# A change to a kernel

A Trainium2 kernel in raw Bass. Each change is traced through the code before it is run; then its result is given, and at the end why.

## The inputs

From the reference program:

~~~python
kernel_name = 'mk_gnn_preln_d4_gnn_r8_f17e12'
~~~

The reference program's inputs, by name, type and shape:

~~~text
x: float32 [256, 768]
src: int32 [4352]
dst: int32 [4352]
edge_type_3: int32 [4352]
edge_type_4: int32 [4352]
L0_gnn_query_embs: float32 [8, 64, 768]
L0_gnn_W_rel1: float32 [3, 768, 768]
L0_gnn_W_root1: float32 [768, 768]
L0_gnn_b1: float32 [768]
L0_gnn_W_rel2: float32 [3, 768, 768]
L0_gnn_W_root2: float32 [768, 768]
L0_gnn_b2: float32 [768]
L0_gnn_Wg: float32 [768, 1536]
L0_gnn_bg: float32 [768]
L0_gnn_Wq: float32 [768, 1536]
L0_gnn_bq: float32 [768]
L1_gnn_W1: float32 [4, 768, 768]
L1_gnn_root1: float32 [768, 768]
L1_gnn_b1: float32 [768]
L1_gnn_W2: float32 [4, 768, 768]
L1_gnn_root2: float32 [768, 768]
L1_gnn_b2: float32 [768]
L1_gnn_W3: float32 [4, 768, 768]
L1_gnn_root3: float32 [768, 768]
L1_gnn_b3: float32 [768]
L2_gnn_W1: float32 [768, 256]
L2_gnn_a_src1: float32 [4, 64]
L2_gnn_a_dst1: float32 [4, 64]
L2_gnn_b1: float32 [256]
L2_gnn_W2: float32 [256, 256]
L2_gnn_a_src2: float32 [1, 256]
L2_gnn_a_dst2: float32 [1, 256]
L2_gnn_b2: float32 [256]
L2_gnn_Wm1: float32 [256, 256]
L2_gnn_bm1: float32 [256]
L2_gnn_Wm2: float32 [256, 768]
L2_gnn_bm2: float32 [768]
L3_gnn_W1: float32 [768, 768]
L3_gnn_a_src1: float32 [8, 96]
L3_gnn_a_dst1: float32 [8, 96]
L3_gnn_b1: float32 [768]
L3_gnn_W2: float32 [768, 768]
L3_gnn_a_src2: float32 [1, 768]
L3_gnn_a_dst2: float32 [1, 768]
L3_gnn_b2: float32 [768]
~~~

## The kernel

This version passes the check below. Parts that the changes do not touch are left out, as marked.

~~~python
from contextlib import ExitStack
import concourse.bass as bass
from concourse import mybir
P = 128
N = 256
NT = N // P
F = 768
KC = F // P
FH = F // 2
E = 4352
EC = E // P
B, L = 8, 64
NB = N // B
LH = L // 2
R3, R4 = 3, 4
PACK = 4608.0
MID = 2048.0
ROUND = 1.5 * 2.0 ** 23
ZU = 2
FOLDED = [s % 5 in (1, 3) for s in range(KC * B)]
STEPS = KC * B
NU = 33
NEG = -1.0e30
EPS = 1e-5
SLOPE = 0.2
F32, F32R, BF16 = mybir.dt.float32, mybir.dt.float32r, mybir.dt.bfloat16
I32, I16 = mybir.dt.int32, mybir.dt.int16
ALU, ACT, AX = mybir.AluOpType, mybir.ActivationFunctionType, mybir.AxisListType
C_IOTA, C_P, C_P64, C_P32 = 0, N, N + 1, N + 2
C_ALL = N + 3
SLOTS = 8
PSLOTS = 3
SELK = 8
BIAS_ROWS = 4
GAT = [(4, 64, 0, 256, 0), (1, 256, 512, 768, 256), (8, 96, 1024, 1792, 768), (1, 768, 2560, 3328, 1536)]
GB_M1, GB_M2 = 512, 2304
PROJ = [(6, 256, 0, 30), (2, 256, 1536, 30), (2, 256, 2048, 30), (2, 768, 2560, 30), (6, 768, 0, 31), (6, 768, 0, 32)]
PTILE = [0, 3, 4, 5, 6, 9, 12]
class Chain:
    def __init__(self, eng, sem):
        self.eng, self.sem, self.n = eng, sem, 0
    def step(self, ins):
        self.n += 1
        ins.then_inc(self.sem, 1)
        self.eng.wait_ge(self.sem, self.n)
def build(nc, x, ei, qT, consts, brows, gbias, gavec, W, out):
    ctx = ExitStack()
    with ctx:
# ... lines 49 to 53 left out
        def sb(name, shape, dt, off=None):
            size = 1
            for s in shape[1:]:
                size *= s
            size *= {F32: 4, F32R: 4, I32: 4, BF16: 2, I16: 2}[dt]
            o = place(size) if off is None else off
            return nc.alloc_sbuf_tensor_at(name, shape, dt, offset=o)
        def sem(name):
            return ctx.enter_context(nc.semaphore(name))
        ps = ctx.enter_context(nc.psum_tensor("ps", [P, 8, 512], F32))
# ... lines 64 to 69 left out
        H = sb("h", [P, NT, F], F32)
# ... lines 71 to 77 left out
        X = sb("x", [P, NT, F], F32)
        ident = sb("ident", [P, P], F32)
        ones = sb("ones", [P, P], F32R)
        onesf = sb("ones_f", [8, P], F32)
        SELn = sb("sel_node", [P, 2, 1024], F32R)
        SELl = sb("sel_query", [P, 2, 512], F32R)
        selb = sb("sel_row", [P, SELK, P], F32R)
# ... lines 85 to 87 left out
        z_off = place(36864)
        HG = sb("hg", [P, B // 2, F], F32R, z_off)
        QG = sb("qg", [P, B, F], F32R, z_off + 4 * F * B // 2)
        g_off = place(24576)
        small = sb("small", [P, 128], F32)
# ... lines 93 to 99 left out
        OH = sb("onehot_src", [P, SLOTS, N], BF16, g_off)
        V = sb("onehot_dst", [P, SLOTS, 3 * N], BF16, g_off + 2 * SLOTS * N)
# ... lines 102 to 108 left out
        PR = sb("prod", [P, PSLOTS, 2048], F32, g_off)
        alpha = sb("alpha", [P, NT, F], F32, g_off + 12288)
        tq = sb("tanh_q", [P, NT, F], F32, g_off + 18432)
        A4 = sb("a4", [P, NT, R4, N], F32R, z_off)
        hau = sb("h_aug", [P, 1568], F32, z_off)
        ald_sb = sb("ald_t", [8, N], F32, z_off + 6400)
        av = sb("a_vec", [P, 4096], F32, z_off + 8192)
        cnt = sb("count", [P, 2, NT, N], F32, z_off + 24576)
        neg = sb("masked", [P, 2, NT, N], F32, z_off + 28672)
        gb = sb("g_bias", [P, 3072], F32, q_off)
        zb = sb("attn", [P, 2, 2048], F32, g_off)
        gtmp = sb("gat_tmp", [P, 2048], F32, g_off + 16384)
        blkS = sb("blk_s", [8, 2048], F32, g_off)
        blkM = sb("blk_m", [8, 2048], F32, g_off + 8192)
        blkD = sb("blk_d", [8, 2048], F32, g_off + 16384)
        gout = sb("g_out", [P, NT, F], F32, y_off + 6144)
        elu_t = sb("elu_t", [P, NT, F], F32, g_off)
        s_const, s_edge, s_x, s_q, s_bias = (sem(n) for n in ("s_const", "s_edge", "s_x", "s_q", "s_bias"))
# ... lines 127 to 129 left out
        s_chain = sem("s_chain")
# ... lines 131 to 145 left out
        s_x2, s_res, s_gv = sem("s_x2"), sem("s_res"), sem("s_gv")
        s_cntT, s_cnt = sem("s_cntT"), sem("s_cnt")
        p_H, p_t, p_hi, p_lo, p_out, p_ev = (sem(n) for n in ("p_H", "p_t", "p_hi", "p_lo", "p_out", "p_ev"))
        g_h, g_al, g_alT, g_blkS, g_ms, g_m, g_mT, g_blk, g_bc, g_zz, g_lk, g_sub, g_rl, g_ex, g_p, g_o, g_el, g_ex2 = (
            sem(n) for n in ("g_h", "g_al", "g_alT", "g_blkS", "g_ms", "g_m", "g_mT", "g_blk", "g_bc", "g_zz",
                             "g_lk", "g_sub", "g_rl", "g_ex", "g_p", "g_o", "g_el", "g_ex2"))
        s_fin, s_store = sem("s_fin"), sem("s_store")
        block = ctx.enter_context(nc.Block())
        def nodes(ap):
            return ap.rearrange("(t p) f -> p t f", p=P)
        def two_banks(nt):
            return ps[:, 2 * nt:2 * nt + 2, 0:FH]
        def halves(ap):
            return ap.rearrange("p (h f) -> p h f", h=2)
        def tile3(j):
            return ps[:, 4 + j, :].rearrange("p (k n) -> p k n", k=2)
        def wait_out(eng, group, t, U):
            if t == 0:
                eng.wait_ge(s_out, group + 1)
            else:
                eng.wait_ge(s_used, 3 * U + 3)
        @block.sync
        def _(sp):
            def load_slab(U, j):
                sp.dma_start(Wr[:, j, :], W[U, :, j, :] if isinstance(U, int)
                             else W[bass.DynSlice(U, 1), :, j, :].rearrange("o p f -> p (o f)")).then_inc(s_raw[j], 16)
            sp.dma_start(const_in[:], consts).then_inc(s_const, 16)
            sp.dma_start(bias_in[:], brows).then_inc(s_bias, 16)
            for j in range(3):
                load_slab(0, j)
            with sp.Fori(1, NU) as U:
                for j in range(3):
                    sp.wait_ge(s_wlo, 3 * U + (j - 2))
                    load_slab(U, j)
            sp.wait_ge(s_fin, 2)
            sp.dma_start(nodes(out), X[:]).then_inc(s_store, 16)
            sp.wait_ge(s_store, 16)
        @block.gpsimd
        def _(pool):
            ch = Chain(pool, s_pchain)
            def w_lo(U):
                for j in range(3):
                    w_lo_slab(U, j)
            def w_lo_slab(U, j):
                pool.wait_ge(s_whi, 3 * U + (j + 1))
                pool.tensor_tensor(Wl[:, j, :], Wr[:, j, :], Wh[:, j, :], ALU.subtract).then_inc(s_wlo, 1)
            def rstd(n):
                pool.wait_ge(s_var, n + 1)
                pool.tensor_tensor(small[:, 48:50], small[:, 44:46], mhalf[:], ALU.pow).then_inc(s_rstd, 1)
            pool.memset(onesf[:], 1.0)
            pool.memset(off_l[:], MID / P)
            pool.memset(off_r[:], -PACK)
            pool.memset(mhalf[:], -0.5).then_inc(s_off, 1)
            pool.wait_ge(s_const, 16)
            def equal(out_, count, rest_, col):
                return pool.tensor_scalar(out_, count.broadcast_to(rest_), const_in[:, col:col + 1], None, ALU.is_equal)
# ... lines 202 to 204 left out
            equal(selb[:], num[:, 0:SELK].unsqueeze(2), [P, SELK, P], C_P32)
            pool.tensor_scalar(ident[:], num, const_in[:, C_P:C_P + 1], None, ALU.is_equal).then_inc(s_cst, 1)
            w_lo(0)
            rstd(0)
# ... lines 209 to 216 left out
            with pool.Fori(0, 2) as i:
                for v in range(1, 6):
                    w_lo(7 * i + (1 + v))
                for f in range(KC):
                    for b in range(B):
# ... lines 222 to 224 left out
                        if f in (3, 5) and b == 2:
                            w_lo_slab(7 * i + 8, (f - 3) // 2)
                        pool.wait_ge(s_mul, ZU * (STEPS * i + (st + 1)))
                        sums = PR[:, st % PSLOTS, 0:1024]
                        ins = pool.tensor_tensor(sums, sums, PR[:, st % PSLOTS, 1024:2048], ALU.add)
                        if FOLDED[st]:
                            ins.then_inc(s_fold, 1)
                            pool.wait_ge(s_fold, sum(FOLDED) * i + sum(FOLDED[:st + 1]))
                            s3 = sums.rearrange("p (n l) -> p n l", l=LH)
                            ins = pool.tensor_tensor(s3[:, :, 0:LH // 2], s3[:, :, 0:LH // 2], s3[:, :, LH // 2:LH], ALU.add)
                        ins.then_inc(s_add, 1)
                w_lo_slab(7 * i + 8, 2)
            pool.wait_ge(s_tr, 2)
            pool.tensor_copy(A4[:], A4i[:]).then_inc(s_a4, 1)
            rstd(1)
            with pool.Fori(0, 3) as i:
                for v in range(5):
                    w_lo(5 * i + (16 + v))
            rstd(2)
            w_lo(31)
            rstd(3)
            w_lo(32)
        @block.scalar
        def _(act):
            ch = Chain(act, s_achain)
            def copy(o, i):
                return act.activation(o, i, ACT.Copy)
            def w_hi_slab(U, j, first=False):
                act.wait_ge(s_raw[j], 16 * U + 16)
                if not first:
                    act.wait_ge(s_used, 3 * U + (j - 2))
                copy(Wh[:, j, :], Wr[:, j, :]).then_inc(s_whi, 1)
            def w_hi(U, first=False):
                for j in range(3):
                    w_hi_slab(U, j, first)
# ... lines 260 to 266 left out
            def relu_norm(n, h_sem):
                act.wait_ge(s_norm, 2 * n + 2)
                for t in range(NT):
                    act.activation(H[:, t, :], H[:, t, :], ACT.Relu).then_inc(h_sem, 1)
            def h_hi(n):
                act.wait_ge(s_H, n)
# ... lines 273 to 364 left out
            def proj_hi(q):
                for j in range(PTILE[q + 1] - PTILE[q]):
                    act.wait_ge(p_t, PTILE[q] + j + 1)
                    copy(YTh[:, 0, 2 * j:2 * j + 2, :], tile3(j)).then_inc(p_hi, 1)
            def gat(g, q):
                hn, c, _, _, _ = GAT[g]
                hv = hau[:, 0:NT * hn * (c + 1)].rearrange("p (t h c) -> p t h c", t=NT, h=hn)
                for t in range(NT):
                    act.wait_ge(p_out, 2 * q + t + 1)
                    if hn * c == F:
                        src = two_banks(t)
                        if hn == 1:
                            dst = halves(hv[:, t, 0, 0:c])
                            copy(dst, src).then_inc(g_h, 1)
                        else:
                            for u in range(2):
                                ins = copy(hv[:, t, 4 * u:4 * u + 4, 0:c],
                                           ps[:, 2 * t + u, 0:FH].rearrange("p (h c) -> p h c", c=c))
                            ins.then_inc(g_h, 1)
                    else:
                        copy(hv[:, t, :, 0:c], ps[:, 2 * t, 0:hn * c].rearrange("p (h c) -> p h c", c=c)).then_inc(g_h, 1)
                w = hn * N
                for t in range(NT):
                    act.wait_ge(g_sub, 2 * g + t + 1)
                    act.activation(zb[:, t, 0:w], zb[:, t, 0:w], ACT.Relu, scale=-1.0).then_inc(g_rl, 1)
                    act.wait_ge(g_rl, 2 * g + t + 1)
                    act.activation(zb[:, t, 0:w], zb[:, t, 0:w], ACT.Exp, scale=-1.0).then_inc(g_ex, 1)
            proj_hi(0)
            gat(0, 0)
            proj_hi(1)
# ... lines 395 to 402 left out
            w_hi(32, first=True)
            act.wait_ge(g_el, 2)
            act.activation(elu_t[:], elu_t[:], ACT.Exp).then_inc(g_ex2, 1)
            proj_hi(5)
            gat(3, 5)
        @block.tensor
        def _(pe):
# ... lines 410 to 505 left out
            with pe.Fori(0, 2) as i:
                T = 15 * i
                U = 7 * i + 1
# ... lines 509 to 582 left out
            def layer1(i, last):
                T = 15 * i + 30
                U = 5 * i + 15
                pe.wait_ge(s_H, 2 * i + 12)
                transposed(H, s_yt)
                if last:
                    pe.wait_ge(s_cnt, 1)
                    for t in range(NT):
                        for u in range(NT):
                            ins = pe.transpose(ps[:, 7, t * N + u * P:t * N + (u + 1) * P],
                                               cnt[:, 1, u, t * P:(t + 1) * P], ident[:])
                    ins.then_inc(s_cntT, 1)
                else:
                    pe.wait_ge(s_a4, 1)
                pe.wait_ge(s_h, 2 * i + 8)
                aggregate(A4, 0, T)
                for v in range(5):
                    last_unit[0] = v == 4
                    product(U + v, v % 2, T + 3 * v, ((3, 0) if last else (2, i)) if v == 0 else None)
                    if v < 3:
                        aggregate(A4, v + 1, T + 3 * (v + 1))
                last_unit[0] = False
# ... lines 605 to 623 left out
                        if k == chunks - 1:
                            mm.then_inc(p_out, 1)
            def gat(g):
                hn, c, _, _, _ = GAT[g]
                pe.wait_ge(g_al, g + 1)
                for k, c0 in ((0, 0), (1, hn)):
                    for t in range(NT):
                        ins = pe.transpose(ps[0:hn, 4, k * N + t * P:k * N + (t + 1) * P],
                                           small[:, 64 + t * 16 + c0:64 + t * 16 + c0 + hn], ident[:])
                ins.then_inc(g_alT, 1)
                w = hn * N
                pieces = [(o, min(512, w - o)) for o in range(0, w, 512)]
                pe.wait_ge(g_blkS, g + 1)
                for o, n in pieces:
                    ins = pe.matmul(ps[:, 4 + o // 512, 0:n], onesf[0:hn, :], blkS[0:hn, o:o + n], start=True, stop=True)
                ins.then_inc(g_ms, 1)
                pe.wait_ge(g_m, g + 1)
                for t in range(NT):
                    ins = pe.transpose(ps[0:hn, 4, t * P:(t + 1) * P], small[:, 96 + t * 8:96 + t * 8 + hn], ident[:])
                ins.then_inc(g_mT, 1)
                pe.wait_ge(g_blk, g + 1)
                pe.wait_ge(g_h, 2 * g + 2)
                for o, n in pieces:
                    pe.matmul(ps[:, o // 512, 0:n], onesf[0:hn, :], blkM[0:hn, o:o + n], start=True, stop=True)
                for o, n in pieces:
                    ins = pe.matmul(ps[:, 4 + o // 512, 0:n], onesf[0:hn, :], blkD[0:hn, o:o + n], start=True, stop=True)
                ins.then_inc(g_bc, 1)
                pe.wait_ge(g_p, 2 * g + 2)
                hv = hau[:, 0:NT * hn * (c + 1)].rearrange("p (t h c) -> p t h c", t=NT, h=hn)
                for d in range(NT):
                    if c == F:
                        todo = [(ps[:, 2 * d + u, 0:FH + u], 0, u * FH, (u + 1) * FH + u) for u in range(2)]
                    else:
                        per = max(1, hn // 2)
                        todo = [(ps[:, 2 * d + h // per, (h % per) * (c + 1):(h % per + 1) * (c + 1)], h, 0, c + 1)
                                for h in range(hn)]
                    for o, h, c0, c1 in todo:
                        for t in range(NT):
                            ins = pe.matmul(o, zb[:, t, h * N + d * P:h * N + (d + 1) * P], hv[:, t, h, c0:c1],
                                            start=(t == 0), stop=(t == 1))
                    ins.then_inc(g_o, 1)
            project(0)
            gat(0)
# ... lines 667 to 675 left out
        def _(dve):
            ch = Chain(dve, s_chain)
            TT = dve.tensor_tensor
            def norm_stats(src):
                for t in range(NT):
                    for h in range(2):
                        ins = dve.bn_stats(small[:, 12 * t + 6 * h:12 * t + 6 * h + 6], src[:, t, h * FH:(h + 1) * FH])
                ch.step(ins)
                for t in range(NT):
                    ins = dve.bn_aggr(small[:, 24 + 2 * t:26 + 2 * t],
                                      small[:, 12 * t:12 * t + 12])
                ch.step(ins)
                mv = small[:, 24:28].rearrange("p (t s) -> p t s", t=NT)
                dve.tensor_scalar(small[:, 44:46], mv[:, :, 1], EPS, None, ALU.add).then_inc(s_var, 1)
            def norm_apply(src, n):
                dve.wait_ge(s_rstd, n + 1)
                for t in range(NT):
                    dve.tensor_scalar(H[:, t, :], src[:, t, :], small[:, 24 + 2 * t:25 + 2 * t], small[:, 48 + t:49 + t],
                                      ALU.subtract, ALU.mult).then_inc(s_norm, 1)
            def h_lo(n):
                for t in range(NT):
                    dve.wait_ge(s_hhi, n + (t + 1))
                    TT(Hl[:, t, :], H[:, t, :], Hh[:, t, :], ALU.subtract).then_inc(s_h, 1)
# ... lines 699 to 792 left out
            with dve.Fori(0, 2) as i:
                T = 15 * i
# ... lines 795 to 833 left out
                for t in range(NT):
                    dve.wait_ge(s_tanh, 2 * i + (t + 1))
                    TT(tq[:, t, :], tq[:, t, :], H[:, t, :], ALU.subtract).then_inc(s_gate1, 1)
                for t in range(NT):
                    dve.wait_ge(s_gate1, 2 * i + (t + 1))
                    dve.wait_ge(s_alpha, 2 * i + (t + 1))
                    TT(tq[:, t, :], tq[:, t, :], alpha[:, t, :], ALU.mult).then_inc(s_gate2, 1)
                for t in range(NT):
                    dve.wait_ge(s_gate2, 2 * i + (t + 1))
# ... lines 843 to 848 left out
            def layer1(i):
                T = 15 * i + 30
                yt_root(T)
                for v in range(1, 5):
                    if not isinstance(i, int) or v != 2:
                        pass
                    else:
                        attention_counts()
                    yt_relation(T + 3 * v, v % 2, deg4, v - 1, 2 * R3 + (R4 * i + v))
            def attention_counts():
                dve.wait_ge(s_cntT, 1)
                cT = ps[:, 7, :].rearrange("p (t n) -> p t n", t=NT)
                ch.step(dve.tensor_copy(neg[:, 0, :, :], cT))
                for t in range(NT):
                    ins = TT(neg[:, 0, t, t * P:(t + 1) * P], neg[:, 0, t, t * P:(t + 1) * P], ident[:], ALU.add)
                ch.step(ins)
                dve.tensor_scalar(neg[:, 1, :, :], cT, 0.0, NEG, ALU.is_equal, ALU.mult)
                ch.step(dve.tensor_scalar(neg[:, 0, :, :], neg[:, 0, :, :], 0.0, NEG, ALU.is_equal, ALU.mult))
            with dve.Fori(0, 2) as i:
                layer1(i)
                h_lo(2 * i + 8)
# ... lines 870 to 877 left out
            for t in range(NT):
                wait_out(dve, 11, t, 29)
                TT(halves(X[:, t, :]), halves(X[:, t, :]), two_banks(t), ALU.add).then_inc(s_res, 1)
            dve.wait_ge(s_res, 2)
            norm_stats(X)
            norm_apply(X, 2)
            dve.wait_ge(s_gv, 32)
            def proj_lo(q):
                for j in range(PTILE[q + 1] - PTILE[q]):
                    dve.wait_ge(p_hi, PTILE[q] + j + 1)
                    TT(YTl[:, 0, 2 * j:2 * j + 2, :], tile3(j), YTh[:, 0, 2 * j:2 * j + 2, :],
                       ALU.subtract).then_inc(p_lo, 1)
            def gat(g, self_loop):
                hn, c, o_s, o_d, o_b = GAT[g]
                hc, w = hn * c, hn * N
                hv = hau[:, 0:NT * hn * (c + 1)].rearrange("p (t h c) -> p t h c", t=NT, h=hn)
                dve.wait_ge(g_h, 2 * g + 2)
                ch.step(dve.memset(hv[:, :, :, c:c + 1], 1.0))
                for t in range(NT):
                    for k, o in ((0, o_s), (1, o_d)):
                        tv = gtmp[:, 0:hc].rearrange("p (h c) -> p h c", h=hn)
                        ch.step(TT(tv, hv[:, t, :, 0:c], av[:, o:o + hc].rearrange("p (h c) -> p h c", h=hn), ALU.mult))
                        ins = dve.tensor_reduce(small[:, 64 + 16 * t + k * hn:64 + 16 * t + k * hn + hn], tv,
                                                AX.X, ALU.add)
                        if (t, k) == (NT - 1, 1):
                            ins.then_inc(g_al, 1)
                            dve.wait_ge(g_al, g + 1)
                        else:
                            ch.step(ins)
                dve.wait_ge(g_alT, g + 1)
                mask = ident[0:hn, 0:hn].unsqueeze(2).broadcast_to([hn, hn, N])
                def blocks(dst, rows):
                    return TT(dst[0:hn, 0:w].rearrange("p (h n) -> p h n", h=hn),
                              rows.unsqueeze(1).broadcast_to([hn, hn, N]), mask, ALU.mult)
                ch.step(dve.tensor_copy(ald_sb[0:hn, :], ps[0:hn, 4, N:2 * N]))
                blocks(blkS, ps[0:hn, 4, 0:N]).then_inc(g_blkS, 1)
                dve.wait_ge(g_ms, g + 1)
                nb_ = (w + 511) // 512
                for t in range(NT):
                    srcs = ps[:, 4:4 + nb_, 0:min(512, w)]
                    if hn > 1:
                        a = srcs.rearrange("p b (h n) -> p (b h) n", n=N)
                    else:
                        a = srcs
                    tv = gtmp[:, 0:w].rearrange("p (h n) -> p h n", h=hn)
                    ch.step(TT(tv, a, neg[:, self_loop, t, :].unsqueeze(1).broadcast_to([P, hn, N]), ALU.add))
                    ch.step(dve.tensor_reduce(small[:, 96 + 8 * t:96 + 8 * t + hn], tv, AX.X, ALU.max))
                mx = small[:, 96:112].rearrange("p (t h) -> p t h", t=NT)[:, :, 0:hn]
                ald = small[:, 64:96].rearrange("p (t h) -> p t h", t=NT)[:, :, hn:2 * hn]
                ch.step(TT(mx, mx, ald, ALU.add))
                dve.scalar_tensor_tensor(out=mx, in0=mx, scalar=SLOPE, in1=mx, op0=ALU.mult, op1=ALU.max).then_inc(g_m, 1)
                dve.wait_ge(g_mT, g + 1)
                blocks(blkD, ald_sb[0:hn, :])
                blocks(blkM, ps[0:hn, 4, 0:N]).then_inc(g_blk, 1)
                dve.wait_ge(g_bc, g + 1)
                for t in range(NT):
                    zt = zb[:, t, 0:w]
                    z3 = zt.rearrange("p (h n) -> p h n", h=hn)
                    pd = ps[:, 4:4 + nb_, 0:min(512, w)]
                    pm = ps[:, 0:nb_, 0:min(512, w)]
                    if hn > 1:
                        pd = pd.rearrange("p b (h n) -> p (b h) n", n=N)
                    als = small[:, 64 + 16 * t:64 + 16 * t + hn].unsqueeze(2).broadcast_to([P, hn, N])
                    ch.step(TT(z3, pd, als, ALU.add))
                    ch.step(dve.scalar_tensor_tensor(out=zt, in0=zt, scalar=SLOPE, in1=zt, op0=ALU.mult, op1=ALU.max))
                    TT(zt.rearrange("p (b n) -> p b n", b=nb_), zt.rearrange("p (b n) -> p b n", b=nb_), pm,
                       ALU.subtract).then_inc(g_sub, 1)
                for t in range(NT):
                    z3 = zb[:, t, 0:w].rearrange("p (h n) -> p h n", h=hn)
                    dve.wait_ge(g_ex, 2 * g + t + 1)
                    TT(z3, z3, cnt[:, self_loop, t, :].unsqueeze(1).broadcast_to([P, hn, N]), ALU.mult).then_inc(g_p, 1)
                for t in range(NT):
                    dve.wait_ge(g_o, 2 * g + t + 1)
                    rd = small[:, 52:52 + hn]
                    if c == F:
                        ch.step(dve.tensor_scalar(rd, ps[:, 2 * t + 1, FH:FH + 1], 1e-16, None, ALU.add))
                        ch.step(dve.reciprocal(rd, rd))
                        ch.step(dve.tensor_scalar(halves(gout[:, t, :]), two_banks(t), rd, None, ALU.mult))
                    else:
                        per = max(1, hn // 2)
                        nbk = 1 if hn == 1 else 2
                        for u in range(nbk):
                            pv = ps[:, 2 * t + u, 0:per * (c + 1)].rearrange("p (h c) -> p h c", h=per)
                            r_ = small[:, 52 + u * per:52 + (u + 1) * per]
                            ch.step(dve.tensor_scalar(r_, pv[:, :, c], 1e-16, None, ALU.add))
                            ch.step(dve.reciprocal(r_, r_))
                            ch.step(TT(gout[:, t, u * per * c:(u + 1) * per * c].rearrange("p (h c) -> p h c", h=per),
                                       pv[:, :, 0:c], r_.unsqueeze(2).broadcast_to([P, per, c]), ALU.mult))
                    ch.step(TT(gout[:, t, 0:hc], gout[:, t, 0:hc], gb[:, o_b:o_b + hc], ALU.add))
            def relu_to_h(hc):
                for t in range(NT):
                    dve.tensor_scalar(H[:, t, 0:hc], gout[:, t, 0:hc], 0.0, None, ALU.max).then_inc(p_H, 1)
            proj_lo(0)
            gat(0, 0)
            relu_to_h(256)
            proj_lo(1)
            gat(1, 0)
            relu_to_h(256)
            proj_lo(2)
            for t in range(NT):
# ... lines 978 to 980 left out
            proj_lo(3)
            for t in range(NT):
                dve.wait_ge(p_out, 6 + t + 1)
                ch.step(TT(halves(gout[:, t, :]), two_banks(t), halves(gb[:, GB_M2:GB_M2 + F]), ALU.add))
            ch.step(TT(X[:], X[:], gout[:], ALU.add))
            norm_stats(X)
            norm_apply(X, 3)
            proj_lo(4)
            gat(2, 1)
            dve.tensor_scalar(elu_t[:], gout[:], 0.0, None, ALU.min).then_inc(g_el, 2)
            ch.step(dve.tensor_scalar(H[:], gout[:], 0.0, None, ALU.max))
            dve.wait_ge(g_ex2, 1)
            for t in range(NT):
                dve.scalar_tensor_tensor(out=H[:, t, :], in0=elu_t[:, t, :], scalar=-1.0, in1=H[:, t, :],
                                         op0=ALU.add, op1=ALU.add).then_inc(p_H, 1)
            proj_lo(5)
            gat(3, 1)
            for t in range(NT):
                TT(X[:, t, :], X[:, t, :], gout[:, t, :], ALU.add).then_inc(s_fin, 1)
def kernel(**inputs):
    import numpy as np
    import concourse.bacc as bacc
    from concourse.bass_utils import run_bass_kernel_spmd
    a = {k: np.asarray(v) for k, v in inputs.items()}
    def unit(w):
        return w.reshape(KC, P, F).transpose(1, 0, 2).reshape(P, 3, 2 * F)
    wg, wq = a["L0_gnn_Wg"], a["L0_gnn_Wq"]
    units = [unit(wg[:, F:].T)]
    for n in "12":
        units.append(unit(a["L0_gnn_W_root" + n]))
        units += [unit(w) for w in a["L0_gnn_W_rel" + n]]
        units += [unit(wg[:, :F].T), unit(wq[:, :F].T), unit(wq[:, F:].T)]
    for n in "123":
        units.append(unit(a["L1_gnn_root" + n]))
        units += [unit(w) for w in a["L1_gnn_W" + n]]
    small_w = [a["L2_gnn_" + n] for n in ("W1", "W2", "Wm1", "Wm2")]
    small_w = [w.reshape(-1, P, w.shape[1]).transpose(1, 0, 2).reshape(P, -1) for w in small_w]
    used = sum(w.shape[1] for w in small_w)
    small_w.append(np.zeros((P, KC * F - used), np.float32))
    units.append(np.concatenate(small_w, axis=1).reshape(P, 3, 2 * F))
    units += [unit(a["L3_gnn_W1"]), unit(a["L3_gnn_W2"])]
    consts = np.zeros((P, C_ALL), np.float32)
    consts[:, C_IOTA:C_IOTA + N] = np.arange(N)
    for col, m in ((C_P, P), (C_P64, 64), (C_P32, 32)):
        consts[:, col] = np.arange(P) % m
    arrays = {
        "x": a["x"],
        "edges": np.stack([a["src"], a["dst"], a["edge_type_3"], a["edge_type_4"]]).reshape(4, EC, P).transpose(2, 0, 1),
        "queries": a["L0_gnn_query_embs"].reshape(B * L, F).T.reshape(KC, P, B * L).transpose(1, 0, 2),
        "consts": consts,
        "biases": np.stack([np.concatenate([a[m], a[n]]) for m, n in (
            ("L0_gnn_b1", "L0_gnn_b2"), ("L0_gnn_bq", "L0_gnn_bq"), ("L1_gnn_b1", "L1_gnn_b2"), ("L1_gnn_b3", "L0_gnn_bg"))]),
        "gat_biases": np.concatenate([a[n] for n in ("L2_gnn_b1", "L2_gnn_b2", "L2_gnn_bm1", "L3_gnn_b1", "L3_gnn_b2",
                                                     "L2_gnn_bm2")]),
        "gat_vectors": np.concatenate([a[n].reshape(-1) for n in (
            "L2_gnn_a_src1", "L2_gnn_a_dst1", "L2_gnn_a_src2", "L2_gnn_a_dst2",
            "L3_gnn_a_src1", "L3_gnn_a_dst1", "L3_gnn_a_src2", "L3_gnn_a_dst2")]),
        "weights": np.stack(units),
    }
    nc = bacc.Bacc("TRN2", target_bir_lowering=False, num_devices=1)
    arrays = {n: np.ascontiguousarray(v) for n, v in arrays.items()}
    args = [nc.dram_tensor(n, v.shape, mybir.dt.from_np(v.dtype), kind="ExternalInput").ap() for n, v in arrays.items()]
    result = nc.dram_tensor("result", (N, F), F32, kind="ExternalOutput").ap()
    build(nc, *args, result)
    r = run_bass_kernel_spmd(nc, [arrays], core_ids=[0])
    return r.results[0]["result"]
~~~

## The check

Each version is built for the chip and then run in the instruction-level simulator with its race detector on. The run must end, and the outputs must be finite and agree with the reference within bounds. A version can fail by a data race, a semaphore race, a deadlock, NaN or inf, wrong values, a read of memory that it has not written, or a refusal by the build. The simulator fills memory that was never written with NaN and refuses most reads of bytes that still belong to an earlier tile.

## Change 1, to the kernel above

~~~diff
--- before.py
+++ after.py
@@ -78,7 +78,7 @@
         X = sb("x", [P, NT, F], F32)
         ident = sb("ident", [P, P], F32)
         ones = sb("ones", [P, P], F32R)
-        onesf = sb("ones_f", [8, P], F32)
+        identb = sb("ident_b", [P, P], BF16)
         SELn = sb("sel_node", [P, 2, 1024], F32R)
         SELl = sb("sel_query", [P, 2, 512], F32R)
         selb = sb("sel_row", [P, SELK, P], F32R)
@@ -111,16 +111,16 @@
         tq = sb("tanh_q", [P, NT, F], F32, g_off + 18432)
         A4 = sb("a4", [P, NT, R4, N], F32R, z_off)
         hau = sb("h_aug", [P, 1568], F32, z_off)
-        ald_sb = sb("ald_t", [8, N], F32, z_off + 6400)
+        MR = sb("max_rows", [64, N], F32R, z_off + 6400)
         av = sb("a_vec", [P, 4096], F32, z_off + 8192)
         cnt = sb("count", [P, 2, NT, N], F32, z_off + 24576)
-        neg = sb("masked", [P, 2, NT, N], F32, z_off + 28672)
+        noedge_d = sb("no_edge_dst", [P, 2, NT, N], BF16, z_off + 28672)
+        noedge_s = sb("no_edge_src", [P, 2, NT, N], BF16, z_off + 30720)
+        looped = sb("looped", [P, NT, N], F32, z_off + 32768)
+        AR = sb("logit_rows", [64, 2, N], F32R, z_off + 34816)
         gb = sb("g_bias", [P, 3072], F32, q_off)
         zb = sb("attn", [P, 2, 2048], F32, g_off)
         gtmp = sb("gat_tmp", [P, 2048], F32, g_off + 16384)
-        blkS = sb("blk_s", [8, 2048], F32, g_off)
-        blkM = sb("blk_m", [8, 2048], F32, g_off + 8192)
-        blkD = sb("blk_d", [8, 2048], F32, g_off + 16384)
         gout = sb("g_out", [P, NT, F], F32, y_off + 6144)
         elu_t = sb("elu_t", [P, NT, F], F32, g_off)
         s_const, s_edge, s_x, s_q, s_bias = (sem(n) for n in ("s_const", "s_edge", "s_x", "s_q", "s_bias"))
@@ -146,9 +146,9 @@
         s_x2, s_res, s_gv = sem("s_x2"), sem("s_res"), sem("s_gv")
         s_cntT, s_cnt = sem("s_cntT"), sem("s_cnt")
         p_H, p_t, p_hi, p_lo, p_out, p_ev = (sem(n) for n in ("p_H", "p_t", "p_hi", "p_lo", "p_out", "p_ev"))
-        g_h, g_al, g_alT, g_blkS, g_ms, g_m, g_mT, g_blk, g_bc, g_zz, g_lk, g_sub, g_rl, g_ex, g_p, g_o, g_el, g_ex2 = (
-            sem(n) for n in ("g_h", "g_al", "g_alT", "g_blkS", "g_ms", "g_m", "g_mT", "g_blk", "g_bc", "g_zz",
-                             "g_lk", "g_sub", "g_rl", "g_ex", "g_p", "g_o", "g_el", "g_ex2"))
+        g_h, g_ald, g_al, g_alT, g_ar, g_ms, g_m, g_mT, g_mr, g_zz, g_mm, g_sl, g_zr, g_sub, g_ex, g_p0, g_p1, g_o, g_el, g_ex2 = (
+            sem(n) for n in ("g_h", "g_ald", "g_al", "g_alT", "g_ar", "g_ms", "g_m", "g_mT", "g_mr", "g_zz", "g_mm",
+                             "g_sl", "g_zr", "g_sub", "g_ex", "g_p0", "g_p1", "g_o", "g_el", "g_ex2"))
         s_fin, s_store = sem("s_fin"), sem("s_store")
         block = ctx.enter_context(nc.Block())
         def nodes(ap):
@@ -159,6 +159,14 @@
             return ap.rearrange("p (h f) -> p h f", h=2)
         def tile3(j):
             return ps[:, 4 + j, :].rearrange("p (k n) -> p k n", k=2)
+        def head_views(g):
+            hn, c = GAT[g][:2]
+            w = hn * N
+            hv = hau[:, 0:NT * hn * (c + 1)].rearrange("p (t h c) -> p t h c", t=NT, h=hn)
+            return hn, c, w, (w + 511) // 512, hv
+        def logit_banks(g, t):
+            wide = GAT[g][0] * N > 1024
+            return (4, 0) if wide else (4 + 2 * t, 2 * t)
         def wait_out(eng, group, t, U):
             if t == 0:
                 eng.wait_ge(s_out, group + 1)
@@ -177,9 +185,10 @@
                 for j in range(3):
                     sp.wait_ge(s_wlo, 3 * U + (j - 2))
                     load_slab(U, j)
-            sp.wait_ge(s_fin, 2)
-            sp.dma_start(nodes(out), X[:]).then_inc(s_store, 16)
-            sp.wait_ge(s_store, 16)
+            for t in range(NT):
+                sp.wait_ge(s_fin, t + 1)
+                sp.dma_start(nodes(out)[:, t, :], X[:, t, :]).then_inc(s_store, 16)
+            sp.wait_ge(s_store, 16 * NT)
         @block.gpsimd
         def _(pool):
             ch = Chain(pool, s_pchain)
@@ -192,7 +201,6 @@
             def rstd(n):
                 pool.wait_ge(s_var, n + 1)
                 pool.tensor_tensor(small[:, 48:50], small[:, 44:46], mhalf[:], ALU.pow).then_inc(s_rstd, 1)
-            pool.memset(onesf[:], 1.0)
             pool.memset(off_l[:], MID / P)
             pool.memset(off_r[:], -PACK)
             pool.memset(mhalf[:], -0.5).then_inc(s_off, 1)
@@ -241,9 +249,27 @@
                 for v in range(5):
                     w_lo(5 * i + (16 + v))
             rstd(2)
+            def attention(g):
+                hn, c, w, _, hv = head_views(g)
+                o_d, loop = GAT[g][3], g // 2
+                pool.wait_ge(g_h, 2 * g + 2)
+                if g > 0:
+                    pool.wait_ge(g_o, 2 * g)
+                pool.tensor_tensor(zb[:, 0, 0:NT * hn * c].rearrange("p (t h c) -> p t h c", t=NT, h=hn), hv[:, :, :, 0:c],
+                                   av[:, o_d:o_d + hn * c].rearrange("p (h c) -> p h c", h=hn).unsqueeze(1).broadcast_to(
+                                       [P, NT, hn, c]), ALU.mult).then_inc(g_ald, 1)
+                pool.wait_ge(g_ex, 2 * g + 1)
+                z3 = zb[:, 0, 0:w].rearrange("p (h n) -> p h n", h=hn)
+                pool.tensor_tensor(z3, z3, cnt[:, loop, 0, :].unsqueeze(1).broadcast_to([P, hn, N]),
+                                   ALU.mult).then_inc(g_p0, 1)
+            pool.wait_ge(s_gv, 32)
+            attention(0)
+            attention(1)
             w_lo(31)
             rstd(3)
+            attention(2)
             w_lo(32)
+            attention(3)
         @block.scalar
         def _(act):
             ch = Chain(act, s_achain)
@@ -383,12 +409,15 @@
                             ins.then_inc(g_h, 1)
                     else:
                         copy(hv[:, t, :, 0:c], ps[:, 2 * t, 0:hn * c].rearrange("p (h c) -> p h c", c=c)).then_inc(g_h, 1)
-                w = hn * N
+                w, nb = hn * N, (hn * N + 511) // 512
+                for t in range(NT):
+                    zbank = logit_banks(g, t)[0]
+                    act.wait_ge(g_zz, 2 * g + t + 1)
+                    act.activation(zb[:, t, 0:w].rearrange("p (b n) -> p b n", b=nb), ps[:, zbank:zbank + nb, 0:min(512, w)],
+                                   ACT.Copy, scale=SLOPE).then_inc(g_sl, 1)
                 for t in range(NT):
                     act.wait_ge(g_sub, 2 * g + t + 1)
-                    act.activation(zb[:, t, 0:w], zb[:, t, 0:w], ACT.Relu, scale=-1.0).then_inc(g_rl, 1)
-                    act.wait_ge(g_rl, 2 * g + t + 1)
-                    act.activation(zb[:, t, 0:w], zb[:, t, 0:w], ACT.Exp, scale=-1.0).then_inc(g_ex, 1)
+                    act.activation(zb[:, t, 0:w], zb[:, t, 0:w], ACT.Exp).then_inc(g_ex, 1)
             proj_hi(0)
             gat(0, 0)
             proj_hi(1)
@@ -624,39 +653,58 @@
                         if k == chunks - 1:
                             mm.then_inc(p_out, 1)
             def gat(g):
-                hn, c, _, _, _ = GAT[g]
+                hn, c, w, _, hv = head_views(g)
+                loop = g // 2
+                heads = range(hn)
+                def bank_of(base, h):
+                    return ps[:, base + h // 2, (h % 2) * N:(h % 2 + 1) * N]
                 pe.wait_ge(g_al, g + 1)
-                for k, c0 in ((0, 0), (1, hn)):
+                for k in range(2):
                     for t in range(NT):
                         ins = pe.transpose(ps[0:hn, 4, k * N + t * P:k * N + (t + 1) * P],
-                                           small[:, 64 + t * 16 + c0:64 + t * 16 + c0 + hn], ident[:])
+                                           small[:, 64 + 16 * k + hn * t:64 + 16 * k + hn * (t + 1)], ident[:])
                 ins.then_inc(g_alT, 1)
-                w = hn * N
-                pieces = [(o, min(512, w - o)) for o in range(0, w, 512)]
-                pe.wait_ge(g_blkS, g + 1)
-                for o, n in pieces:
-                    ins = pe.matmul(ps[:, 4 + o // 512, 0:n], onesf[0:hn, :], blkS[0:hn, o:o + n], start=True, stop=True)
-                ins.then_inc(g_ms, 1)
+                pe.wait_ge(g_ar, g + 1)
+                pe.wait_ge(g_h, 2 * g + 2)
+                for t in range(NT):
+                    for h in heads:
+                        o = bank_of(4 * (1 - t), h)
+                        pe.matmul(o, selb[0:64, h, :], AR[:, 0, :], start=True, stop=False)
+                        ins = pe.matmul(o, identb[:], noedge_d[:, loop, t, :], start=False, stop=True)
+                    ins.then_inc(g_ms, 1)
                 pe.wait_ge(g_m, g + 1)
                 for t in range(NT):
-                    ins = pe.transpose(ps[0:hn, 4, t * P:(t + 1) * P], small[:, 96 + t * 8:96 + t * 8 + hn], ident[:])
+                    ins = pe.transpose(ps[0:hn, 4, t * P:(t + 1) * P], small[:, 96 + hn * t:96 + hn * (t + 1)], ident[:])
                 ins.then_inc(g_mT, 1)
-                pe.wait_ge(g_blk, g + 1)
-                pe.wait_ge(g_h, 2 * g + 2)
-                for o, n in pieces:
-                    pe.matmul(ps[:, o // 512, 0:n], onesf[0:hn, :], blkM[0:hn, o:o + n], start=True, stop=True)
-                for o, n in pieces:
-                    ins = pe.matmul(ps[:, 4 + o // 512, 0:n], onesf[0:hn, :], blkD[0:hn, o:o + n], start=True, stop=True)
-                ins.then_inc(g_bc, 1)
-                pe.wait_ge(g_p, 2 * g + 2)
-                hv = hau[:, 0:NT * hn * (c + 1)].rearrange("p (t h c) -> p t h c", t=NT, h=hn)
+                pe.wait_ge(g_mr, g + 1)
+                for t in range(NT):
+                    zbank, mbank = logit_banks(g, t)
+                    if t > 0 and w > 1024:
+                        pe.wait_ge(g_zr, 2 * g + t)
+                    for h0 in range(0, hn, 2):
+                        n = min(2, hn - h0)
+                        pe.matmul(ps[:, zbank + h0 // 2, 0:n * N].rearrange("p (h n) -> p h n", h=n),
+                                  AR[:, 0, t * P:(t + 1) * P], selb[0:64, h0:h0 + n, 0:1].broadcast_to([64, n, N]),
+                                  start=True, stop=False)
+                        for h in range(h0, h0 + n):
+                            ins = pe.matmul(bank_of(zbank, h), selb[0:64, h, :], AR[:, 1, :], start=False, stop=(h == h0 + n - 1))
+                    ins.then_inc(g_zz, 1)
+                    if t > 0 and w > 1024:
+                        pe.wait_ge(g_sub, 2 * g + t)
+                    for h in heads:
+                        o = bank_of(mbank, h)
+                        pe.matmul(o, selb[0:64, h, :], MR[:], start=True, stop=False)
+                        ins = pe.matmul(o, identb[:], noedge_s[:, loop, t, :], start=False, stop=True)
+                    ins.then_inc(g_mm, 1)
+                pe.wait_ge(g_p0, g + 1)
+                pe.wait_ge(g_p1, g + 1)
                 for d in range(NT):
                     if c == F:
                         todo = [(ps[:, 2 * d + u, 0:FH + u], 0, u * FH, (u + 1) * FH + u) for u in range(2)]
                     else:
                         per = max(1, hn // 2)
                         todo = [(ps[:, 2 * d + h // per, (h % per) * (c + 1):(h % per + 1) * (c + 1)], h, 0, c + 1)
-                                for h in range(hn)]
+                                for h in heads]
                     for o, h, c0, c1 in todo:
                         for t in range(NT):
                             ins = pe.matmul(o, zb[:, t, h * N + d * P:h * N + (d + 1) * P], hv[:, t, h, c0:c1],
@@ -858,12 +906,16 @@
             def attention_counts():
                 dve.wait_ge(s_cntT, 1)
                 cT = ps[:, 7, :].rearrange("p (t n) -> p t n", t=NT)
-                ch.step(dve.tensor_copy(neg[:, 0, :, :], cT))
-                for t in range(NT):
-                    ins = TT(neg[:, 0, t, t * P:(t + 1) * P], neg[:, 0, t, t * P:(t + 1) * P], ident[:], ALU.add)
+                dve.tensor_scalar(noedge_d[:, 1, :, :], cT, 0.0, NEG, ALU.is_equal, ALU.mult)
+                dve.tensor_scalar(noedge_s[:, 1, :, :], cnt[:, 1, :, :], 0.0, -NEG, ALU.is_equal, ALU.mult)
+                dve.tensor_scalar(noedge_s[:, 0, :, :], cnt[:, 0, :, :], 0.0, -NEG, ALU.is_equal, ALU.mult)
+                dve.tensor_copy(identb[:], ident[:])
+                dve.tensor_scalar(AR[:], ident[0:64, 0:1].unsqueeze(2).broadcast_to([64, 2, N]), 0.0, None, ALU.mult)
+                ch.step(dve.tensor_copy(looped[:], cT))
+                for t in range(NT):
+                    ins = TT(looped[:, t, t * P:(t + 1) * P], looped[:, t, t * P:(t + 1) * P], ident[:], ALU.add)
                 ch.step(ins)
-                dve.tensor_scalar(neg[:, 1, :, :], cT, 0.0, NEG, ALU.is_equal, ALU.mult)
-                ch.step(dve.tensor_scalar(neg[:, 0, :, :], neg[:, 0, :, :], 0.0, NEG, ALU.is_equal, ALU.mult))
+                ch.step(dve.tensor_scalar(noedge_d[:, 0, :, :], looped[:], 0.0, NEG, ALU.is_equal, ALU.mult))
             with dve.Fori(0, 2) as i:
                 layer1(i)
                 h_lo(2 * i + 8)
@@ -887,91 +939,80 @@
                     dve.wait_ge(p_hi, PTILE[q] + j + 1)
                     TT(YTl[:, 0, 2 * j:2 * j + 2, :], tile3(j), YTh[:, 0, 2 * j:2 * j + 2, :],
                        ALU.subtract).then_inc(p_lo, 1)
-            def gat(g, self_loop):
-                hn, c, o_s, o_d, o_b = GAT[g]
-                hc, w = hn * c, hn * N
-                hv = hau[:, 0:NT * hn * (c + 1)].rearrange("p (t h c) -> p t h c", t=NT, h=hn)
+            def rows_hi_lo(rows, src, hn, done):
+                ch.step(dve.tensor_copy(rows[0:hn], src))
+                TT(rows[32:32 + hn], src, rows[0:hn], ALU.subtract).then_inc(done, 1)
+            def gat(g, last=False):
+                hn, c, w, nb, hv = head_views(g)
+                o_s, o_b = GAT[g][2], GAT[g][4]
+                hc = hn * c
+                ch.step(dve.memset(hv[:, :, :, c:c + 1], 1.0))
                 dve.wait_ge(g_h, 2 * g + 2)
-                ch.step(dve.memset(hv[:, :, :, c:c + 1], 1.0))
-                for t in range(NT):
-                    for k, o in ((0, o_s), (1, o_d)):
-                        tv = gtmp[:, 0:hc].rearrange("p (h c) -> p h c", h=hn)
-                        ch.step(TT(tv, hv[:, t, :, 0:c], av[:, o:o + hc].rearrange("p (h c) -> p h c", h=hn), ALU.mult))
-                        ins = dve.tensor_reduce(small[:, 64 + 16 * t + k * hn:64 + 16 * t + k * hn + hn], tv,
-                                                AX.X, ALU.add)
-                        if (t, k) == (NT - 1, 1):
-                            ins.then_inc(g_al, 1)
-                            dve.wait_ge(g_al, g + 1)
-                        else:
-                            ch.step(ins)
+                tv = gtmp[:, 0:NT * hc].rearrange("p (t h c) -> p t h c", t=NT, h=hn)
+                ch.step(TT(tv, hv[:, :, :, 0:c], av[:, o_s:o_s + hc].rearrange("p (h c) -> p h c", h=hn).unsqueeze(
+                    1).broadcast_to([P, NT, hn, c]), ALU.mult))
+                dve.tensor_reduce(small[:, 64:64 + NT * hn], gtmp[:, 0:NT * hc].rearrange("p (h c) -> p h c", c=c),
+                                  AX.X, ALU.add)
+                dve.wait_ge(g_ald, g + 1)
+                dve.tensor_reduce(small[:, 80:80 + NT * hn], zb[:, 0, 0:NT * hc].rearrange("p (h c) -> p h c", c=c),
+                                  AX.X, ALU.add).then_inc(g_al, 1)
                 dve.wait_ge(g_alT, g + 1)
-                mask = ident[0:hn, 0:hn].unsqueeze(2).broadcast_to([hn, hn, N])
-                def blocks(dst, rows):
-                    return TT(dst[0:hn, 0:w].rearrange("p (h n) -> p h n", h=hn),
-                              rows.unsqueeze(1).broadcast_to([hn, hn, N]), mask, ALU.mult)
-                ch.step(dve.tensor_copy(ald_sb[0:hn, :], ps[0:hn, 4, N:2 * N]))
-                blocks(blkS, ps[0:hn, 4, 0:N]).then_inc(g_blkS, 1)
-                dve.wait_ge(g_ms, g + 1)
-                nb_ = (w + 511) // 512
-                for t in range(NT):
-                    srcs = ps[:, 4:4 + nb_, 0:min(512, w)]
+                rows_hi_lo(AR, ps[0:hn, 4, :].rearrange("p (k n) -> p k n", k=2), hn, g_ar)
+                for t in range(NT):
+                    dve.wait_ge(g_ms, 2 * g + t + 1)
+                    srcs = ps[:, 4 * (1 - t):4 * (1 - t) + nb, 0:min(512, w)]
                     if hn > 1:
-                        a = srcs.rearrange("p b (h n) -> p (b h) n", n=N)
-                    else:
-                        a = srcs
-                    tv = gtmp[:, 0:w].rearrange("p (h n) -> p h n", h=hn)
-                    ch.step(TT(tv, a, neg[:, self_loop, t, :].unsqueeze(1).broadcast_to([P, hn, N]), ALU.add))
-                    ch.step(dve.tensor_reduce(small[:, 96 + 8 * t:96 + 8 * t + hn], tv, AX.X, ALU.max))
-                mx = small[:, 96:112].rearrange("p (t h) -> p t h", t=NT)[:, :, 0:hn]
-                ald = small[:, 64:96].rearrange("p (t h) -> p t h", t=NT)[:, :, hn:2 * hn]
+                        srcs = srcs.rearrange("p b (h n) -> p (b h) n", n=N)
+                    ins = dve.tensor_reduce(small[:, 96 + hn * t:96 + hn * (t + 1)], srcs, AX.X, ALU.max)
+                ch.step(ins)
+                mx, ald = small[:, 96:96 + NT * hn], small[:, 80:80 + NT * hn]
                 ch.step(TT(mx, mx, ald, ALU.add))
                 dve.scalar_tensor_tensor(out=mx, in0=mx, scalar=SLOPE, in1=mx, op0=ALU.mult, op1=ALU.max).then_inc(g_m, 1)
                 dve.wait_ge(g_mT, g + 1)
-                blocks(blkD, ald_sb[0:hn, :])
-                blocks(blkM, ps[0:hn, 4, 0:N]).then_inc(g_blk, 1)
-                dve.wait_ge(g_bc, g + 1)
-                for t in range(NT):
-                    zt = zb[:, t, 0:w]
-                    z3 = zt.rearrange("p (h n) -> p h n", h=hn)
-                    pd = ps[:, 4:4 + nb_, 0:min(512, w)]
-                    pm = ps[:, 0:nb_, 0:min(512, w)]
-                    if hn > 1:
-                        pd = pd.rearrange("p b (h n) -> p (b h) n", n=N)
-                    als = small[:, 64 + 16 * t:64 + 16 * t + hn].unsqueeze(2).broadcast_to([P, hn, N])
-                    ch.step(TT(z3, pd, als, ALU.add))
-                    ch.step(dve.scalar_tensor_tensor(out=zt, in0=zt, scalar=SLOPE, in1=zt, op0=ALU.mult, op1=ALU.max))
-                    TT(zt.rearrange("p (b n) -> p b n", b=nb_), zt.rearrange("p (b n) -> p b n", b=nb_), pm,
-                       ALU.subtract).then_inc(g_sub, 1)
-                for t in range(NT):
-                    z3 = zb[:, t, 0:w].rearrange("p (h n) -> p h n", h=hn)
-                    dve.wait_ge(g_ex, 2 * g + t + 1)
-                    TT(z3, z3, cnt[:, self_loop, t, :].unsqueeze(1).broadcast_to([P, hn, N]), ALU.mult).then_inc(g_p, 1)
+                rows_hi_lo(MR, ps[0:hn, 4, 0:N], hn, g_mr)
+                for t in range(NT):
+                    zbank, mbank = logit_banks(g, t)
+                    zt = zb[:, t, 0:w].rearrange("p (b n) -> p b n", b=nb)
+                    z_, m_ = (ps[:, b:b + nb, 0:min(512, w)] for b in (zbank, mbank))
+                    dve.wait_ge(g_zz, 2 * g + t + 1)
+                    dve.wait_ge(g_sl, 2 * g + t + 1)
+                    TT(zt, zt, z_, ALU.max).then_inc(g_zr, 1)
+                    dve.wait_ge(g_zr, 2 * g + t + 1)
+                    dve.wait_ge(g_mm, 2 * g + t + 1)
+                    TT(zt, zt, m_, ALU.subtract).then_inc(g_sub, 1)
+                dve.wait_ge(g_ex, 2 * g + 2)
+                z3 = zb[:, 1, 0:w].rearrange("p (h n) -> p h n", h=hn)
+                TT(z3, z3, cnt[:, g // 2, 1, :].unsqueeze(1).broadcast_to([P, hn, N]), ALU.mult).then_inc(g_p1, 1)
                 for t in range(NT):
                     dve.wait_ge(g_o, 2 * g + t + 1)
-                    rd = small[:, 52:52 + hn]
                     if c == F:
+                        rd = small[:, 52 + t:53 + t]
                         ch.step(dve.tensor_scalar(rd, ps[:, 2 * t + 1, FH:FH + 1], 1e-16, None, ALU.add))
                         ch.step(dve.reciprocal(rd, rd))
-                        ch.step(dve.tensor_scalar(halves(gout[:, t, :]), two_banks(t), rd, None, ALU.mult))
-                    else:
-                        per = max(1, hn // 2)
-                        nbk = 1 if hn == 1 else 2
-                        for u in range(nbk):
-                            pv = ps[:, 2 * t + u, 0:per * (c + 1)].rearrange("p (h c) -> p h c", h=per)
-                            r_ = small[:, 52 + u * per:52 + (u + 1) * per]
-                            ch.step(dve.tensor_scalar(r_, pv[:, :, c], 1e-16, None, ALU.add))
-                            ch.step(dve.reciprocal(r_, r_))
-                            ch.step(TT(gout[:, t, u * per * c:(u + 1) * per * c].rearrange("p (h c) -> p h c", h=per),
-                                       pv[:, :, 0:c], r_.unsqueeze(2).broadcast_to([P, per, c]), ALU.mult))
+                        dve.scalar_tensor_tensor(out=halves(X[:, t, :]), in0=two_banks(t), scalar=rd,
+                                                 in1=halves(X[:, t, :]), op0=ALU.mult, op1=ALU.add).then_inc(s_fin, 1)
+                        continue
+                    per = max(1, hn // 2)
+                    nbk = 1 if hn == 1 else 2
+                    pv = ps[:, 2 * t:2 * t + nbk, 0:per * (c + 1)].rearrange("p b (h c) -> p b h c", h=per)
+                    r_ = small[:, 52:52 + hn].rearrange("p (b h) -> p b h", b=nbk)
+                    ch.step(dve.tensor_scalar(r_, pv[:, :, :, c], 1e-16, None, ALU.add))
+                    ch.step(dve.reciprocal(r_, r_))
+                    ch.step(TT(gout[:, t, 0:hc].rearrange("p (b h c) -> p b h c", b=nbk, h=per), pv[:, :, :, 0:c],
+                               r_.unsqueeze(3).broadcast_to([P, nbk, per, c]), ALU.mult))
                     ch.step(TT(gout[:, t, 0:hc], gout[:, t, 0:hc], gb[:, o_b:o_b + hc], ALU.add))
             def relu_to_h(hc):
                 for t in range(NT):
                     dve.tensor_scalar(H[:, t, 0:hc], gout[:, t, 0:hc], 0.0, None, ALU.max).then_inc(p_H, 1)
             proj_lo(0)
-            gat(0, 0)
+            ch.step(dve.tensor_scalar(MR[:], ident[0:64, 0:1].broadcast_to([64, N]), 0.0, None, ALU.mult))
+            gat(0)
             relu_to_h(256)
             proj_lo(1)
-            gat(1, 0)
+            for t in range(NT):
+                ins = TT(X[:, t, :], X[:, t, :], gb[:, GB_M2:GB_M2 + F], ALU.add)
+            ch.step(ins)
+            gat(1)
             relu_to_h(256)
             proj_lo(2)
             for t in range(NT):
@@ -981,12 +1022,12 @@
             proj_lo(3)
             for t in range(NT):
                 dve.wait_ge(p_out, 6 + t + 1)
-                ch.step(TT(halves(gout[:, t, :]), two_banks(t), halves(gb[:, GB_M2:GB_M2 + F]), ALU.add))
-            ch.step(TT(X[:], X[:], gout[:], ALU.add))
+                ins = TT(halves(X[:, t, :]), halves(X[:, t, :]), two_banks(t), ALU.add)
+            ch.step(ins)
             norm_stats(X)
             norm_apply(X, 3)
             proj_lo(4)
-            gat(2, 1)
+            gat(2)
             dve.tensor_scalar(elu_t[:], gout[:], 0.0, None, ALU.min).then_inc(g_el, 2)
             ch.step(dve.tensor_scalar(H[:], gout[:], 0.0, None, ALU.max))
             dve.wait_ge(g_ex2, 1)
@@ -994,9 +1035,11 @@
                 dve.scalar_tensor_tensor(out=H[:, t, :], in0=elu_t[:, t, :], scalar=-1.0, in1=H[:, t, :],
                                          op0=ALU.add, op1=ALU.add).then_inc(p_H, 1)
             proj_lo(5)
-            gat(3, 1)
+            o_b = GAT[3][4]
             for t in range(NT):
-                TT(X[:, t, :], X[:, t, :], gout[:, t, :], ALU.add).then_inc(s_fin, 1)
+                ins = TT(X[:, t, :], X[:, t, :], gb[:, o_b:o_b + F], ALU.add)
+            ch.step(ins)
+            gat(3)
 def kernel(**inputs):
     import numpy as np
     import concourse.bacc as bacc
~~~

### Trace

1. The hunks, in order.
 - Allocations: `onesf` (512 B) becomes `identb` (bf16, 256 B).
 - Aliases at `z_off`: `MR`, `noedge_d`, `noedge_s`, `looped`, `AR`; `neg`, `ald_sb` and `blkS/M/D` go.
 - Semaphores: `g_ald, g_ar, g_mr, g_mm, g_sl, g_zr, g_p0, g_p1` replace `g_blkS, g_blk, g_bc, g_lk, g_rl, g_p`.
 - Helpers `head_views` and `logit_banks` appear.
 - SP stores X in two DMAs.
 - Pool loses the `onesf` memset and gains `attention(g)` four times.
 - ACT: scaled Copy from PSUM, then one Exp.
 - PE `gat`: new row matmuls, accumulated masks, two-stage waits.
 - DVE: `attention_counts`, `gat`, and the bias folded into X.

2. Bytes at `z_off`. `hau` takes 1568*4 = 6272. `MR` spans 6400..7424, `av` 8192..24576, `cnt` 24576..28672, `noedge_d` 28672..30720, `noedge_s` 30720..32768, `looped` 32768..34816, `AR` 34816..36864. This ends exactly at `place(36864)`, with no overlap among them. `A4` covers 0..8192, so `MR` lies on it. `MR` is zeroed after `proj_lo(0)`, whose `p_hi` follows `p_t` from PE transposes issued after the last `aggregate(A4...)`; matmuls complete in program order, so those reads are over.

3. Are all 64 rows of `AR` and `MR` written before PE reads them? `AR` is zeroed in `attention_counts` from `ident[0:64, 0:1]` times 0, `MR` before `gat(0)`. `rows_hi_lo` then fills rows 0..hn-1 and 32..32+hn-1. `selb` is 1 where p % 32 equals h, so head h picks rows h and 32+h, the high and low parts. Stale rows from a wider head count are finite and meet a zero. No NaN source is found here.

4. Operands of `rows_hi_lo`. The subtract takes one PSUM input and one SBUF input, both at partition 0, and writes partition 32. Only one tensor comes from PSUM, as the Trainium skill's PSUM page requires, and the cross-quadrant hang needs two SBUF inputs. `ch.step` orders the read of `rows[0:hn]`. Legal.

5. Orientation. `cnt` is [src, dst], and `cT` has dst on partitions. In `g_ms`, out[m, n] = als[n] + noedge_d[dst m, src n], reduced over n: the masked maximum per dst. The z matmuls give `AR[:, 0, t*P..]` as stationary against a broadcast selector, als[src m], plus `AR[:, 1]`, ald[n]. The m bank is max[dst n] + noedge_s[src m, dst n], where noedge_s is +1e30 without an edge. z - m is then about -1e30 and Exp gives 0. A dst with no edge has m near -2e29 + 1e30 > 0, so Exp still gives 0. The old Relu clamp is not needed.

6. Accumulation flags. In `g_ms` two heads share a bank: head 0 runs start then accumulate and is closed before head 1's start clears the bank's bits. Data stays, as the Trainium skill's PSUM page says. In z, one start covers both halves (512 columns), then each half accumulates with `start=False`. Head h0 has no stop of its own, but `last_mm` has no effect on the hardware. Values are right.

7. Banks for g=0 (w=1024, nb=2). `g_ms` t=0 uses 4,5 and t=1 uses 0,1, the latter after `g_h` 2, so ACT has emptied them. The transpose into bank 4 waits `g_m`, after both DVE reduces. z t=0 uses 4,5 after `g_mr`, m 0,1; t=1 uses 6,7 and 2,3. The t=1 banks are disjoint from the t=0 banks that ACT and DVE read. For g=1 and g=3 nb is 1, within the same pattern.

8. Banks for g=2 (w=2048, nb=4, pair (4,0)). z of t=0 fills 4..7 and m fills 0..3. For t=1 PE waits `g_zr` 2*2+1 = 5, the DVE max of t=0, itself after `g_sl` 5, so both readers have finished. m of t=1 waits `g_sub` 5. Is there a cycle? PE z0, m0 need nobody further; ACT Copy 0 needs `g_zz` 5; DVE max needs `g_sl` 5; the subtract needs `g_mm` 5; PE z1 follows. The ACT second loop starts after Copy 1, which needs `g_zz` 6, reachable. No cycle.

9. `zb[:, 0]` ownership. Pool writes NT*hn*c = 512, 512, 1536, 1536 elements, at most 2048, after `g_o` 2g, so PE has stopped reading the old weights. DVE reduces it, `g_al` follows, and ACT overwrites only after `g_zz`, later on that chain. Pool multiplies t=0 after `g_ex` 2g+1, DVE multiplies t=1 after 2g+2, and PE waits `g_p0` and `g_p1`. `elu_t` shares the bytes; Pool's g=3 write waits `g_h` 8, which follows project(5) and hence `p_H` written from `elu_t`. Ordered.

10. Could the moved memset race? It runs before `g_h`, while ACT may write `hv[..., 0:c]`. The memset touches only column c, with no shared byte. For g>0 the previous reads by PE ended at `g_o` 2g, which DVE waited on, and Pool's ended at `g_ald`. A detector using bounding boxes could complain, but byte for byte nothing conflicts.

11. Pool order and weights. `attention(0)` and `attention(1)` precede `w_lo(31)`; projections 0..3 use unit 30, finished in the loop (5*2+16+4 = 30). Unit 31 is first needed by project(4), after `rstd(3)`. `w_lo(32)` follows `attention(2)`, before project(5), and ACT's `w_hi(32)` comes before `proj_hi(5)`. The exact ACT place of `w_hi(31)` is left out. Nothing printed closes a cycle.

12. `small`: als 64..80, ald 80..96, mx 96..112 for hn=8; the PE slices 64+16k+hn*t match. `rd` is 52+t. The first reduce lacks its own increment, but `g_al` comes from a later instruction of the strict FIFO DVE queue.

13. `attention_counts`: `looped` is stepped before the diagonal add, which is stepped before `noedge_d[:, 0]`. `cnt[:, 0]` is now read here; its writer is left out. `identb` is written here, well before `g_ar`.

14. X and output. `GB_M2` is added to X after `norm_apply(X, 2)`, and the banks later: the same sum. For g=3 only, c == F: X gets its bias stepped, then `scalar_tensor_tensor` with one PSUM input, and `s_fin` 1 and 2. Two DMAs share `s_store`, but the wait is for the full 32, so no partial count is relied on. `onesf` has no printed use left.

15. Weighing. No certain fault was met. The riskiest new access is the reuse of banks 4..7 and 0..3 for t=1 at eight heads, closed by `pe.wait_ge(g_zr, 2 * g + t)` and `pe.wait_ge(g_sub, 2 * g + t)`. What remains is the unseen writer of `cnt[:, 0]` and the early memset beside ACT's copies. The forecast is a pass.

Verdict before the run: it passes the check (chance of passing: 77 in 100).

### Result

The version passed the check.

## Why change 1 passed

A near version failed with a data race:

~~~text
RaceCondition: Single-core race (core 0)
WRITE(small_72) without proper synchronization with prior op READ(small_72) which is DVE instruction #838, but this WRITE is only synchronized with DVE instructions through #837.
[cut]
~~~

From that version to this one:

~~~diff
--- before.py
+++ after.py
@@ -987,5 +987,5 @@
                     dve.wait_ge(g_o, 2 * g + t + 1)
                     if c == F:
-                        rd = small[:, 52:53]
+                        rd = small[:, 52 + t:53 + t]
                         ch.step(dve.tensor_scalar(rd, ps[:, 2 * t + 1, FH:FH + 1], 1e-16, None, ALU.add))
                         ch.step(dve.reciprocal(rd, rd))
~~~

The place easiest to break is the `c == F` branch, which only `gat(3)` takes. Its last instruction, `scalar_tensor_tensor(... scalar=rd ...)`, now increments `s_fin` instead of going through `ch.step`. DVE never waits on `s_fin`, so when the t=1 trip starts, nothing has waited for the t=0 read of `rd`. The next waits, on `g_o`, concern PE.

The line that keeps this right is `rd = small[:, 52 + t:53 + t]`: t=0 uses column 52 and t=1 column 53, so the t=1 write touches no byte still being read.

The near version had `small[:, 52:53]` for both trips. Its message reports a write to `small_72` after a read by DVE #838, synchronized only through #837. Likely #837 is the t=0 `reciprocal`, the last chained step, #838 the t=0 `scalar_tensor_tensor`, and the write the t=1 `tensor_scalar`.

The kernel before the change reused column 52 safely because the reading `tensor_scalar` into `gout` was wrapped in `ch.step`.

The deciding rule follows the message: a DVE write needs a wait or an explicit drain that covers the earlier DVE read of the same bytes, program order alone not counting. Harm from that overlap on a chip is not run.

The trace in hindsight. The forecast was right. Step 12 records the deciding fact in passing, "`rd` is 52+t", and step 14 lists the `scalar_tensor_tensor` with `s_fin` 1 and 2, but neither joins them: the t=1 write against the unwaited t=0 read was never asked about. The bytes of step 2, the element counts of step 9 (512, 512, 1536, 1536) and the waits of step 8 recount correctly.

The pass settles, for the checker only, the doubts left in step 15: the writer of `cnt[:, 0]` and the early memset beside ACT's copies. Steps 2, 11 and 13 leaned partly on left-out lines.

To carry over. When a change replaces a chained last read with an increment that the same engine never waits on, check whether the next loop trip rewrites the scratch operand; here only a column per trip keeps the two apart.
